# Patch embedding, random-feature attention and a GELU feed-forward block

A Trainium2 kernel in raw Bass, and a series of changes to it. Each change is traced through the code, then its result is given.

The kernel embeds 64 images in 18 tiles of 128 patches, runs attention over 16 groups of four images, and ends with a feed-forward block over 17 row blocks of 256. Each engine has its own instruction stream: the sync engine issues the DMAs, the tensor engine multiplies into PSUM, scalar and vector split values into high and low parts and apply functions, and gpsimd prepares constants, weights and small sums. The embedding uses three input buffers and a ring of three result slots; attention and feed-forward run as software pipelines whose loops unroll two cycles. Buffers are reused across phases, for example `kp_all` and `qp` first hold raw weights. Semaphore counts order everything: each DMA adds 16, a compute step that others wait for adds 1, and a wait names the total that its data stands for.

## The inputs

The reference program's inputs, by name, type and shape:

~~~text
x: float32 [64, 96, 96, 3]
txt: float32 [64, 32, 192]
L0_tok_W: float32 [768, 192]
L0_tok_b: float32 [192]
L0_attn_Wq: float32 [192, 192]
L0_attn_Wk: float32 [192, 192]
L0_attn_Wv: float32 [192, 192]
L0_attn_Wo: float32 [192, 192]
L0_attn_proj: float32 [64, 16]
L0_ffn_in_weight: float32 [768, 192]
L0_ffn_in_bias: float32 [768]
L0_ffn_out_weight: float32 [768, 192]
~~~

## The kernel

This version passes the check below. Parts that the changes do not touch are left out, as marked.

~~~python
from contextlib import ExitStack
import numpy as np
import concourse.bass as bass
from concourse import mybir
from concourse.alu_op_type import AluOpType as ALU
F32 = mybir.dt.float32
F32R = mybir.dt.float32r
ACT = mybir.ActivationFunctionType
AX_X = mybir.AxisListType.X
P = 128
IMAGES, SIDE, CHANNELS, PATCH = 64, 96, 3, 16
GRID = SIDE // PATCH
PATCHES = GRID * GRID
TEXT = 32
SEQ = PATCHES + TEXT
DIM, HEADS = 192, 12
DH = DIM // HEADS
FEAT = 64
PATCH_DIM = PATCH * PATCH * CHANNELS
KC = PATCH_DIM // P
HID = 768
HC = HID // P
LN_EPS = 1e-5
KERNEL_EPS = 1e-4
REST = DIM - P
PAIRS = HEADS // 2
HALF = DIM // 2
VW = DH + 1
QUAD = 32
G = 4
GROUPS = IMAGES // G
GT = G * SEQ
EMB_TILES = IMAGES * PATCHES // P
SUB = 2
LOADS = 3
BODY = SUB * LOADS
ROUNDS = EMB_TILES // BODY
RING = 3
FT = 256
F_ITERS = IMAGES * SEQ // FT
TT = FT // P
def split_passes(hi0, lo0, hi1, lo1, x_hi0, x_lo0, x_st1):
    return [(hi0, x_hi0), (lo0, x_hi0), (hi0, x_lo0), (hi1, x_st1), (lo1, x_st1[0:REST])]
def since(value):
    return max(value, 0) if isinstance(value, int) else value
class Weights:
    def __init__(self, nc, ctx):
        def sb(name, shape, dt=F32):
            return ctx.enter_context(nc.sbuf_tensor(name, shape, dt))
        self.w0_hi = sb("w0_hi", [P, 4 * DIM], F32R)
        self.w0_lo = sb("w0_lo", [P, 4 * DIM], F32R)
        self.w1_hi = sb("w1_hi", [P, 4 * DIM], F32R)
        self.w1_lo = sb("w1_lo", [P, 4 * DIM], F32R)
        self.proj_st = sb("proj_st", [3 * QUAD, P], F32R)
        self.sel = sb("sel", [P, HEADS * FEAT], F32R)
        self.diag_w = sb("diag_w", [HALF, QUAD])
        self.ident = sb("ident", [P, P])
        self.w1a_hi = sb("w1a_hi", [P, HID], F32R)
        self.w1a_lo = sb("w1a_lo", [P, HID], F32R)
        self.w1b_hi = sb("w1b_hi", [P, HID], F32R)
        self.w1b_lo = sb("w1b_lo", [P, HID], F32R)
        self.w2_parts = sb("w2_parts", [P, HC, 2, DIM], F32R)
        self.b1 = sb("b1_sb", [P, HC])
class Embedding:
    def __init__(self, nc, ctx, raw, acc, x_tiles, tok_w, tok_b, patches):
        def sb(name, shape, dt=F32):
            return ctx.enter_context(nc.sbuf_tensor(name, shape, dt))
        def sem(name):
            return ctx.enter_context(nc.semaphore(name))
        self.nc, self.raw, self.acc = nc, raw, acc
        self.x_tiles, self.tok_w, self.tok_b, self.patches = x_tiles, tok_w, tok_b, patches
        self.w_raw = sb("emb_w_raw", [P, KC, DIM])
        self.w_parts = sb("emb_w_parts", [P, KC, 2, DIM], F32R)
        self.bias = sb("emb_bias", [P, DIM])
        self.x_hi = sb("emb_x_hi", [P, RING, KC, P], F32R)
        self.x_lo = sb("emb_x_lo", [P, RING, KC, P], F32R)
        self.part = sb("emb_part", [P, RING, DIM])
        self.emb = sb("emb_out", [P, RING, DIM])
        self.tok_w_in = sem("emb_tok_w_in")
        self.loaded = [sem(f"emb_loaded{s}") for s in range(LOADS)]
        self.w_split = sem("emb_w_split")
        self.hi_done = sem("emb_hi_done")
        self.lo_done = sem("emb_lo_done")
        self.mm_done = sem("emb_mm_done")
        self.part_done = sem("emb_part_done")
        self.out_done = sem("emb_out_done")
        self.stored = [sem(f"emb_stored{s}") for s in range(RING)]
    def sync_first(self, sp):
        def load(n):
            sp.dma_start(self.raw[n], self.x_tiles[n]).then_inc(self.loaded[n], 16)
        load(0)
        sp.dma_start(self.w_raw[:], self.tok_w.rearrange("(c p) n -> p c n", p=P)).then_inc(self.tok_w_in, 16)
        sp.dma_start(self.bias[:], self.tok_b.unsqueeze(0).to_broadcast([P, DIM])).then_inc(self.tok_w_in, 16)
        for n in range(1, LOADS):
            load(n)
    def sync_tile(self, sp, r, u, more=True):
        t = r * BODY + u
        if u % SUB == 0 and more:
            k = u // SUB
            sp.wait_ge(self.lo_done, t + SUB)
            sp.dma_start(self.raw[k], self.x_tiles[bass.ds(r * LOADS + (k + LOADS), 1)].squeeze(0)
                         ).then_inc(self.loaded[k], 16)
        sp.wait_ge(self.out_done, t + 1)
        sp.dma_start(self.patches[bass.ds(t * P, P), :], self.emb[:, u % RING]).then_inc(self.stored[u % RING], 16)
    def scalar_tile(self, act, r, u):
        t = r * BODY + u
        n, s = u // SUB, u % SUB
        if s == 0:
            act.wait_ge(self.loaded[n], 16 * (r + 1))
        act.wait_ge(self.mm_done, since(t - RING + 1))
        self.nc.scalar.activation(self.x_hi[:, u % RING], self.raw[n][:, :, s * P:(s + 1) * P],
                                  ACT.Copy).then_inc(self.hi_done, 1)
    def vector_first(self, dve):
        dve.wait_ge(self.tok_w_in, 32)
        self.nc.vector.tensor_copy(self.w_parts[:, :, 0], self.w_raw[:]).then_inc(self.w_split, 1)
        dve.wait_ge(self.w_split, 1)
        self.nc.vector.tensor_tensor(self.w_parts[:, :, 1], self.w_raw[:], self.w_parts[:, :, 0].bitcast(F32),
                                     ALU.subtract).then_inc(self.w_split, 1)
    def vector_finish(self, dve, r, u):
        t, s = r * BODY + u, u % RING
        dve.wait_ge(self.mm_done, t + 1)
        dve.wait_ge(self.out_done, since(t - RING + 1))
        self.nc.vector.tensor_tensor(self.part[:, s], self.acc[s][:, DIM:2 * DIM], self.bias[:],
                                     ALU.add).then_inc(self.part_done, 1)
        dve.wait_ge(self.part_done, t + 1)
        dve.wait_ge(self.stored[s], 16 * (r * (BODY // RING) + u // RING))
        self.nc.vector.tensor_tensor(self.emb[:, s], self.acc[s][:, 0:DIM], self.part[:, s],
                                     ALU.add).then_inc(self.out_done, 1)
    def vector_tile(self, dve, r, u):
        t = r * BODY + u
        n, s = u // SUB, u % SUB
        dve.wait_ge(self.hi_done, t + 1)
        dve.wait_ge(self.mm_done, since(t - RING + 1))
        self.nc.vector.tensor_tensor(self.x_lo[:, u % RING], self.raw[n][:, :, s * P:(s + 1) * P],
                                     self.x_hi[:, u % RING].bitcast(F32), ALU.subtract).then_inc(self.lo_done, 1)
        if u > 0:
            self.vector_finish(dve, r, u - 1)
        elif not isinstance(r, int) or r > 0:
            self.vector_finish(dve, r - 1, BODY - 1)
    def tensor_tile(self, pe, r, u):
        t, s = r * BODY + u, u % RING
        pe.wait_ge(self.lo_done, t + 1)
        pe.wait_ge(self.out_done, since(t - RING + 1))
        for c in range(KC):
            self.nc.tensor.matmul(self.acc[s][:, 0:2 * DIM], self.x_hi[:, s, c],
                                  self.w_parts[:, c].rearrange("p k n -> p (k n)"),
                                  start=(c == 0), stop=False, skip_group_check=True)
            last = self.nc.tensor.matmul(self.acc[s][:, 0:DIM], self.x_lo[:, s, c], self.w_parts[:, c, 0],
                                         start=False, stop=(c == KC - 1), skip_group_check=True)
        last.then_inc(self.mm_done, 1)
    def rounds(self, eng, tile, between=lambda: None):
        for u in range(BODY):
            tile(eng, 0, u)
        between()
        with eng.Fori(1, ROUNDS - 1) as r:
            for u in range(BODY):
                tile(eng, r, u)
class FeedForward:
    def __init__(self, nc, ctx, w, e, banks, mixed, mixed_stored, out):
        def sb(name, shape, dt=F32):
            return ctx.enter_context(nc.sbuf_tensor(name, shape, dt))
        def sem(name):
            return ctx.enter_context(nc.semaphore(name))
        def cut(buffer, *sizes):
            letters = " ".join("abcd"[:len(buffer.shape) - 1])
            flat = buffer.rearrange(f"p {letters} -> p ({letters})")
            ends = np.cumsum(sizes)
            return [flat[:, int(end - size):int(end)] for size, end in zip(sizes, ends)]
        def rows(piece):
            return piece.rearrange("p (b d) -> p b d", b=TT)
# ... lines 171 to 213 left out
    def rows(self, dram, g):
        return dram[bass.ds(g * FT, FT), :].rearrange("(a p) d -> p a d", p=P)
    def pipeline(self, eng, cycle):
        def single(i):
            cycle(eng, i, i % 2, [0 <= i + d < F_ITERS for d in (-2, -1, 0, 1, 2)])
        single(2)
        with eng.Fori(3, F_ITERS - 3, 2) as i:
            cycle(eng, i, 1, [True] * 5)
            cycle(eng, i + 1, 0, [True] * 5)
        for i in range(F_ITERS - 2, F_ITERS + 2):
            single(i)
    def load(self, sp, g, par):
        if isinstance(g, int) and g < GROUPS:
            sp.wait_ge(self.mixed_stored, 16 * (g + 1))
        sp.wait_ge(self.xn_ready, since(TT * g))
        sp.dma_start(self.h_in[par][:], self.rows(self.rows_in, g)).then_inc(self.h_loaded, 16)
    def load_residual(self, sp, g):
        sp.wait_ge(self.part_ready, since(TT * g))
        sp.dma_start(self.h_res[:], self.rows(self.rows_in, g)).then_inc(self.res_loaded, 16)
# ... lines 233 to 239 left out
    def transposed_hi(self, act, g, par):
        act.wait_ge(self.up_mm, since(HC * (g - 1)))
        act.wait_ge(self.x_transposed, 2 * g + 1)
        self.nc.scalar.activation(self.xt0[par][:, 0], self.tr[0][:, 0:FT], ACT.Copy).then_inc(self.xt_hi, 1)
        act.wait_ge(self.x_transposed, 2 * g + 2)
        self.nc.scalar.activation(self.xt1[par][0:REST], self.tr[1][0:REST, 0:FT], ACT.Copy).then_inc(self.xt_hi, 1)
    def take_moments(self, dve, g, par):
        dve.wait_ge(self.h_loaded, 16 * (g + 1))
        for b in range(TT):
            self.nc.vector.bn_stats(self.bn_st[:, b], self.h_in[par][:, b]).then_inc(self.stats, 1)
        dve.wait_ge(self.stats, TT * (g + 1))
        self.nc.vector.memset(self.carrier[:], 0.0)
        for b in range(TT):
            self.nc.vector.bn_aggr(self.bn_mv[par][:, b], self.bn_st[:, b]).then_inc(self.moments, 1)
    def norm(self, dve, g, par):
        dve.wait_ge(self.rstd_ready, g + 1)
        dve.wait_ge(self.x_transposed, since(2 * g))
        for b in range(TT):
            self.nc.vector.tensor_scalar(self.xn[:, b], self.h_in[par][:, b], self.bn_mv[par][:, b, 0:1],
                                         self.rstd[:, b:b + 1], ALU.subtract, ALU.mult).then_inc(self.xn_ready, 1)
    def transposed_lo(self, dve, g, par):
        dve.wait_ge(self.xt_hi, 2 * g + 1)
        self.nc.vector.tensor_tensor(self.xt0[par][:, 1], self.tr[0][:, 0:FT], self.xt0[par][:, 0].bitcast(F32),
                                ALU.subtract).then_inc(self.xt_lo, 1)
        dve.wait_ge(self.xt_hi, 2 * g + 2)
        self.nc.vector.tensor_tensor(self.xt1[par][REST:P], self.tr[1][0:REST, 0:FT], self.xt1[par][0:REST].bitcast(F32),
                                ALU.subtract).then_inc(self.xt_lo, 1)
    def residual(self, dve, g, par):
# ... lines 268 to 278 left out
    def transpose_x(self, pe, g):
        pe.wait_ge(self.xn_ready, TT * (g + 1))
        pe.wait_ge(self.xt_lo, since(2 * g))
        for cols, bank in ((slice(0, P), self.tr[0]), (slice(P, DIM), self.tr[1][0:REST])):
            for b in range(TT):
                last = self.nc.tensor.transpose(bank[:, b * P:(b + 1) * P], self.xn[:, b, cols], self.w.ident[:])
            last.then_inc(self.x_transposed, 1)
    def up_chunk(self, pe, g, par, c):
# ... lines 287 to 290 left out
        s = slice(c * P, (c + 1) * P)
        ps5 = split_passes(self.w.w1a_hi[:, s], self.w.w1a_lo[:, s], self.w.w1b_hi[:, s], self.w.w1b_lo[0:REST, s],
                           self.xt0[par][:, 0], self.xt0[par][:, 1], self.xt1[par][:])
        for n, (wt, x) in enumerate(ps5):
# ... lines 295 to 308 left out
    def gelu(self, act, g, c, prev):
        bank = self.up[c % 2][:, 0:FT]
        act.wait_ge(self.up_mm, HC * g + c + 1)
        if prev:
            act.wait_ge(self.hid_lo_ready, HC * (g - 1) + c + 1)
        self.nc.scalar.activation(self.hid[:, c], bank, ACT.Gelu, bias=self.w.b1[:, c:c + 1]
                                  ).then_inc(self.gelu_done, 1)
        if prev:
            act.wait_ge(self.down_mm, HC * (g - 1) + c + 1)
        self.nc.scalar.activation(self.hid_hi[:, c], bank, ACT.Gelu, bias=self.w.b1[:, c:c + 1]
                                  ).then_inc(self.hid_hi_ready, 1)
    def hidden_lo(self, dve, g, c, prev):
        dve.wait_ge(self.hid_hi_ready, HC * g + c + 1)
        if prev:
            dve.wait_ge(self.down_mm, HC * (g - 1) + c + 1)
        self.nc.vector.tensor_tensor(self.hid_lo[:, c], self.hid[:, c], self.hid_hi[:, c].bitcast(F32),
                                     ALU.subtract).then_inc(self.hid_lo_ready, 1)
    def sync_cycle(self, sp, i, par, exists):
        prev2, prev, cur, nxt, nxt2 = exists
        if nxt2:
            self.load(sp, i + 2, par)
        if prev:
            self.load_residual(sp, i - 1)
# ... lines 332 to 334 left out
    def gpsimd_cycle(self, pool, i, par, exists):
        prev2, prev, cur, nxt, nxt2 = exists
        if nxt2:
            self.root(pool, i + 2, par)
    def scalar_cycle(self, act, i, par, exists):
        prev2, prev, cur, nxt, nxt2 = exists
        if cur:
            for c in range(HC):
                self.gelu(act, i, c, prev)
                if c == 2 and nxt:
                    self.transposed_hi(act, i + 1, 1 - par)
    def vector_cycle(self, dve, i, par, exists):
# ... lines 347 to 351 left out
        if cur:
            for c in range(HC):
                self.hidden_lo(dve, i, c, prev)
                if c == 2 and nxt:
                    self.transposed_lo(dve, i + 1, 1 - par)
                if c == 3 and nxt2:
                    self.take_moments(dve, i + 2, par)
    def tensor_cycle(self, pe, i, par, exists):
        prev2, prev, cur, nxt, nxt2 = exists
        for c in range(HC):
            if cur:
                self.up_chunk(pe, i, par, c)
            if prev:
                self.down_chunk(pe, i - 1, 1 - par, c)
            if c == 2 and nxt:
                self.transpose_x(pe, i + 1)
def all_phases(nc, w, x_tiles, tok_w, tok_b, w_all, proj_t, w1_t, b1, w2, txt, patches, mixed, out):
    with ExitStack() as ctx:
        def sb(name, shape, dt=F32):
            return ctx.enter_context(nc.sbuf_tensor(name, shape, dt))
        def ps(name, shape):
            return ctx.enter_context(nc.psum_tensor(name, shape, F32))
        def sem(name):
            return ctx.enter_context(nc.semaphore(name))
# ... lines 376 to 410 left out
        wide = ps("wide", [P, 4, 512])
        w0_raw, w1_raw, w1a_raw, w1b_raw = (kp_all[:, b] for b in range(G))
        w2_raw = qp[:].rearrange("p q t -> p (q t)")[:, 0:HC * DIM].rearrange("p (c n) -> p c n", c=HC)
        raw = [sb(f"emb_raw{n}", [P, KC, SUB * P])[:] for n in range(LOADS)]
        proj_raw = sb("proj_raw", [QUAD, P])
        proj_sc = sb("proj_sc", [QUAD, P])
        sel_raw = sb("sel_raw", [QUAD, HEADS // 2 * FEAT])
        e = Embedding(nc, ctx, raw, [wide[:, s] for s in range(RING)], x_tiles, tok_w, tok_b, patches)
        const_pool = sem("const_pool")
        proj_cleared = sem("proj_cleared")
        const_ready = sem("const_ready")
        att_raw_in = sem("att_raw_in")
        ffn_raw_in = sem("ffn_raw_in")
        att_weights = sem("att_weights")
        ffn_weights = sem("ffn_weights")
# ... lines 426 to 473 left out
        def tok(b):
            return slice(b * SEQ, (b + 1) * SEQ)
        def passes(c0, c1, x0, x1, t):
            return split_passes(w.w0_hi[:, c0:c1], w.w0_lo[:, c0:c1], w.w1_hi[:, c0:c1], w.w1_lo[0:REST, c0:c1],
                                x0[:, 0, t], x0[:, 1, t], x1[:, t])
        OUTPUT_BANKS = (2, 3, 0, 1)
        LAST_OUTPUT_BANKS = (2, 3, 2, 3)
        def feature_banks(b):
            return (wide[0:SEQ, 2:4], wide[0:SEQ, 0:2], pj_banks[0:SEQ], wide[0:SEQ, 2:4])[b][:, :, 0:3 * P]
        LOOP_FROM, LOOP_TO = 3, GROUPS - 3
        def pipeline(eng, emit):
            def single(i):
                emit(i, i % 2, [0 <= i + d < GROUPS for d in (-2, -1, 0, 1, 2)])
            for i in range(LOOP_FROM):
                single(i)
            with eng.Fori(LOOP_FROM, LOOP_TO - 1, 2) as i:
                emit(i, LOOP_FROM % 2, [True] * 5)
                emit(i + 1, (LOOP_FROM + 1) % 2, [True] * 5)
            for i in range(LOOP_TO, GROUPS):
                single(i)
        patch_rows = patches.rearrange("(b n) d -> b n d", n=PATCHES)
        @block.sync
        def _(sp):
            def load_tokens(g, dst, done):
                sp.dma_start(dst[0:PATCHES], patch_rows[bass.ds(g * G, G)].rearrange("b s d -> s b d")
                             ).then_inc(done, 16)
                sp.dma_start(dst[PATCHES:SEQ], txt[bass.ds(g * G, G)].rearrange("b s d -> s b d")
                             ).then_inc(done, 16)
            def load(g):
                sp.wait_ge(xn_ready, since(G * g))
                load_tokens(g, h_in, h_loaded)
            def load_residual(g):
                sp.wait_ge(res_ready, since(G * g))
                load_tokens(g, h_res, res_loaded)
            def store(g):
                sp.wait_ge(res_ready, G * (g + 1))
                sp.dma_start(mixed[bass.ds(g * G, G)].rearrange("b s d -> s b d"), h_out[:]).then_inc(h_stored, 16)
            def stack_up(g, par):
                sp.wait_ge(fq_mm, since(PAIRS * (g - 1)))
                sp.wait_ge(qk_hi_ready, 4 * (g + 1))
                for j in range(3):
                    for row in (0, 2):
                        sp.dma_start(stack[par][row * QUAD:(row + 1) * QUAD, j].bitcast(F32),
                                     qk_hi[j * QUAD:(j + 1) * QUAD].bitcast(F32)).then_inc(stacked, 16)
                sp.wait_ge(qk_lo_ready, 4 * (g + 1))
                for j in range(3):
                    sp.dma_start(stack[par][QUAD:2 * QUAD, j].bitcast(F32),
                                 qk_lo[j * QUAD:(j + 1) * QUAD].bitcast(F32)).then_inc(stacked, 16)
            e.sync_first(sp)
            sp.dma_start(w0_raw, w_all[0:P, :]).then_inc(att_raw_in, 16)
            sp.dma_start(w1_raw[0:REST], w_all[P:DIM, :]).then_inc(att_raw_in, 16)
            sp.dma_start(w1_raw[REST:P], w_all[P:DIM, :]).then_inc(att_raw_in, 16)
            sp.wait_ge(proj_cleared, 1)
            for r in range(2):
                sp.dma_start(proj_raw[r * DH:(r + 1) * DH, r * FEAT:(r + 1) * FEAT], proj_t).then_inc(att_raw_in, 16)
            sp.dma_start(w1a_raw, w1_t[0:P, :]).then_inc(ffn_raw_in, 16)
            sp.dma_start(w1b_raw[0:REST], w1_t[P:DIM, :]).then_inc(ffn_raw_in, 16)
            sp.dma_start(w1b_raw[REST:P], w1_t[P:DIM, :]).then_inc(ffn_raw_in, 16)
            sp.dma_start(w.b1[:], b1).then_inc(ffn_raw_in, 16)
            sp.dma_start(w2_raw, w2.rearrange("(c p) n -> p c n", p=P)).then_inc(ffn_raw_in, 16)
            def first_group():
                for s in range(2):
                    sp.wait_ge(e.stored[s], 16)
                load(0)
            e.rounds(sp, e.sync_tile, first_group)
            for u in range(BODY):
                e.sync_tile(sp, ROUNDS - 1, u, False)
                if u == 1:
                    load(1)
                if u == 4:
                    stack_up(0, 0)
            for s in range(RING):
                sp.wait_ge(e.stored[s], 16 * EMB_TILES // RING)
            load_residual(0)
            def emit(i, par, exists):
                prev2, prev, cur, nxt, nxt2 = exists
                if nxt2:
                    load(i + 2)
                elif nxt:
                    f.load(sp, 0, 0)
                if prev2:
                    store(i - 2)
                    load_residual(i - 1)
                if nxt:
                    stack_up(i + 1, 1 - par)
            pipeline(sp, emit)
            f.load(sp, 1, 1)
            f.load_residual(sp, 0)
            store(GROUPS - 2)
            load_residual(GROUPS - 1)
            f.load(sp, 2, 0)
            f.load(sp, 3, 1)
            store(GROUPS - 1)
            sp.wait_ge(h_stored, 16 * GROUPS)
            f.pipeline(sp, f.sync_cycle)
            sp.wait_ge(f.stored, 16 * F_ITERS)
        @block.gpsimd
        def _(pool):
            nc.gpsimd.memset(pow_tile[:], -0.5).then_inc(const_pool, 1)
            nc.gpsimd.memset(f.pow_tile[:], -0.5).then_inc(const_pool, 1)
            nc.gpsimd.memset(f.ln_eps[:], LN_EPS).then_inc(const_pool, 1)
            nc.gpsimd.memset(ln_eps[:], LN_EPS).then_inc(const_pool, 1)
            nc.gpsimd.memset(eps_tile[:], KERNEL_EPS).then_inc(const_pool, 1)
            for s in range(2):
                nc.gpsimd.memset(v_aug[s][:], 1.0).then_inc(const_pool, 1)
            nc.gpsimd.memset(bounds[:], 0.0).then_inc(const_pool, 1)
            nc.gpsimd.memset(context[:], 0.0).then_inc(const_pool, 1)
            nc.gpsimd.memset(proj_raw[:], 0.0).then_inc(proj_cleared, 1)
            steps = {}
            def chained(done, ins):
                steps[done] = steps.get(done, 0) + 1
                ins.then_inc(done, 1)
                pool.wait_ge(done, steps[done])
            chained(const_ready, nc.gpsimd.memset(w.ident[:], 1.0))
            chained(const_ready, nc.gpsimd.memset(sel_raw[:], -1.0))
            chained(const_ready, nc.gpsimd.memset(w.sel[:].bitcast(F32), 0.0))
# ... lines 590 to 616 left out
            def root(g):
                pool.wait_ge(moments, G * (g + 1))
                pool.wait_ge(xn_ready, since(G * g))
                nc.gpsimd.tensor_tensor(var_eps[:], bn_mv[:, :, 1], ln_eps[:], ALU.add).then_inc(var_ready, 1)
                pool.wait_ge(var_ready, g + 1)
                nc.gpsimd.tensor_tensor(rstd[:], var_eps[:], pow_tile[:], ALU.pow).then_inc(rstd_ready, 1)
            pool.wait_ge(const_pool, 9)
            root(0)
            pool.wait_ge(ffn_raw_in, 16 * 5)
            splits = ((w1a_raw, w.w1a_hi[:], w.w1a_lo[:]), (w1b_raw, w.w1b_hi[:], w.w1b_lo[:]),
                      (w2_raw, w.w2_parts[:, :, 0], w.w2_parts[:, :, 1]))
            for value, hi, lo in splits:
                chained(ffn_weights, nc.gpsimd.tensor_copy(hi, value))
                chained(ffn_weights, nc.gpsimd.tensor_tensor(lo, value, hi.bitcast(F32), ALU.subtract))
            root(1)
            def emit(i, par, exists):
# ... lines 633 to 637 left out
                if cur:
                    for b in (2, 3):
                        pool.wait_ge(kp_exp, G * i + b + 1)
                        nc.gpsimd.tensor_tensor(kp[:, b], kp[:, b],
                                                eps_tile[0:SEQ].to_broadcast([SEQ, HEADS * FEAT]),
                                                ALU.add).then_inc(kp23_ready, 1)
                    for p in range(PAIRS):
                        pool.wait_ge(qp_exp, PAIRS * i + p + 1)
                        nc.gpsimd.tensor_tensor(qp[:, p], qp[:, p], eps_tile[:].to_broadcast([P, GT]),
                                                ALU.add).then_inc(qp_ready, 1)
            pipeline(pool, emit)
# ... lines 649 to 652 left out
        def _(act):
            def transposed_hi(g):
                act.wait_ge(v_mm, since(G * g))
                act.wait_ge(x_transposed, 2 * g + 1)
                nc.scalar.activation(xt0[:, 0], pj[1][:, 0:GT], ACT.Copy).then_inc(xt_hi, 1)
                act.wait_ge(x_transposed, 2 * g + 2)
                nc.scalar.activation(xt1[0:REST], pj[0][0:REST, 0:GT], ACT.Copy).then_inc(xt_hi, 1)
            def qk_parts(g, par, chunks):
                if chunks[0] == 0:
# ... lines 662 to 669 left out
            def exp_k(g):
                act.wait_ge(ctx_mm, since(G * g))
                for b in range(G):
                    act.wait_ge(fk_mm, G * g + b + 1)
                    nc.scalar.activation(kp[:, b].rearrange("p (a c) -> p a c", a=2), feature_banks(b),
                                         ACT.Exp).then_inc(kp_exp, 1)
            def exp_q(g, pairs):
                act.wait_ge(att_mm, since(G * g))
                for p in pairs:
                    act.wait_ge(fq_mm, PAIRS * g + p + 1)
                    nc.scalar.activation(qp[:, p], wide[:, p % 4, 0:GT], ACT.Exp).then_inc(qp_exp, 1)
# ... lines 681 to 698 left out
            def output_hi(g):
                act.wait_ge(wo_mm, since(G * g))
                act.wait_ge(o_transposed, 2 * g + 1)
                nc.scalar.activation(ot0[:, 0], pj[1][:, 0:GT], ACT.Copy).then_inc(ot_hi, 1)
                act.wait_ge(o_transposed, 2 * g + 2)
                nc.scalar.activation(ot1[0:REST], pj[0][0:REST, 0:GT], ACT.Copy).then_inc(ot_hi, 1)
            e.rounds(act, e.scalar_tile)
            for u in range(BODY):
                e.scalar_tile(act, ROUNDS - 1, u)
# ... lines 708 to 754 left out
        def _(dve):
            def take_moments(g):
                dve.wait_ge(h_loaded, 32 * (g + 1))
                for b in range(G):
                    nc.vector.bn_stats(bn_st[:, b], h_in[:, b]).then_inc(stats, 1)
                dve.wait_ge(stats, G * (g + 1))
                nc.vector.memset(carrier[:], 0.0)
                for b in range(G):
                    nc.vector.bn_aggr(bn_mv[:, b], bn_st[:, b]).then_inc(moments, 1)
            def norm(g):
                dve.wait_ge(rstd_ready, g + 1)
                dve.wait_ge(x_transposed, since(2 * g))
                for b in range(G):
                    nc.vector.tensor_scalar(xn[:, b], h_in[:, b], bn_mv[:, b, 0:1], rstd[:, b:b + 1],
                                            ALU.subtract, ALU.mult).then_inc(xn_ready, 1)
            def transposed_lo(g):
                dve.wait_ge(xt_hi, 2 * g + 1)
                nc.vector.tensor_tensor(xt0[:, 1], pj[1][:, 0:GT], xt0[:, 0].bitcast(F32),
                                        ALU.subtract).then_inc(xt_lo, 1)
                dve.wait_ge(xt_hi, 2 * g + 2)
                nc.vector.tensor_tensor(xt1[REST:P], pj[0][0:REST, 0:GT], xt1[0:REST].bitcast(F32),
                                        ALU.subtract).then_inc(xt_lo, 1)
            def qk_rests(g, chunks):
                for c in chunks:
                    dve.wait_ge(qk_sq_ready, 4 * g + c + 1)
                    nc.vector.tensor_tensor(qk_lo[:, c], pj[c % 2][0:HALF, 0:GT],
                                            qk_hi[:, c].bitcast(F32), ALU.subtract).then_inc(qk_lo_ready, 1)
# ... lines 782 to 791 left out
            def bound_of_k(g):
# ... lines 793 to 799 left out
                nc.vector.tensor_tensor(bound_k[:],
                                        wide[2 * QUAD:P, 0, 0:GT].rearrange("p (b s) -> p b s", b=G),
                                        stab_k[2 * QUAD:P].unsqueeze(2).to_broadcast([FEAT, G, SEQ]),
                                        ALU.add).then_inc(bound_k_ready, 1)
                flat = bound_k[:].rearrange("p b s -> p (b s)")
# ... lines 805 to 810 left out
            def bound_of_q(g):
                dve.wait_ge(fq_mm, since(PAIRS * g))
                nc.vector.tensor_copy(nb_q[0:FEAT], wide[0:FEAT, 0, 0:GT]).then_inc(nbq_hi, 1)
                dve.wait_ge(nbq_hi, g + 1)
                nc.vector.tensor_tensor(nb_q[FEAT:P], wide[0:FEAT, 0, 0:GT], nb_q[0:FEAT].bitcast(F32),
                                        ALU.subtract).then_inc(nbq_ready, 1)
            def add_eps(g):
                for b in range(2):
                    dve.wait_ge(kp_exp, G * g + b + 1)
                    nc.vector.tensor_scalar(kp[:, b], kp[:, b], KERNEL_EPS, None, ALU.add).then_inc(kp01_ready, 1)
            def divide(g):
# ... lines 822 to 828 left out
                for n in range(G):
                    dve.wait_ge(den_ready, 2 * g + 1 + n // 2)
                    nc.vector.tensor_tensor(attn[:, n].rearrange("p (h d) -> p h d", h=HEADS),
                                            sums[n // 2][:, n % 2, :, 0:DH],
                                            den[:, n].unsqueeze(2).to_broadcast([SEQ, HEADS, DH]),
                                            ALU.mult).then_inc(attn_ready, 1)
            def output_lo(g):
                dve.wait_ge(wo_mm, since(G * g))
                dve.wait_ge(ot_hi, 2 * g + 1)
                nc.vector.tensor_tensor(ot0[:, 1], pj[1][:, 0:GT], ot0[:, 0].bitcast(F32),
                                        ALU.subtract).then_inc(ot_lo, 1)
                dve.wait_ge(ot_hi, 2 * g + 2)
                nc.vector.tensor_tensor(ot1[REST:P], pj[0][0:REST, 0:GT], ot1[0:REST].bitcast(F32),
                                        ALU.subtract).then_inc(ot_lo, 1)
            def residual(g, banks):
# ... lines 844 to 849 left out
            e.vector_first(dve)
            e.rounds(dve, e.vector_tile)
            take_moments(0)
            for u in range(BODY):
# ... lines 854 to 864 left out
            def emit(i, par, exists):
# ... lines 866 to 871 left out
                    residual(i - 2, OUTPUT_BANKS)
                if cur:
                    maxima(i, 0)
                    maxima(i, 1)
                    maxima(i, 2)
                if nxt:
                    transposed_lo(i + 1)
                elif cur:
                    f.norm(dve, 0, 0)
                if cur:
                    maxima(i, 3)
                if nxt:
                    qk_rests(i + 1, (0, 1))
                elif cur:
                    f.transposed_lo(dve, 0, 0)
                if cur:
                    bound_of_k(i)
                    bound_of_q(i)
                if nxt:
                    qk_rests(i + 1, (2, 3))
                if prev:
                    divide(i - 1)
                if cur:
                    add_eps(i)
                if nxt2:
                    take_moments(i + 2)
                if prev:
                    output_lo(i - 1)
                if not nxt:
                    f.take_moments(dve, 1, 1)
            pipeline(dve, emit)
            g = GROUPS - 1
            f.norm(dve, 1, 1)
            f.hidden_lo(dve, 0, 0, False)
            residual(g - 1, LAST_OUTPUT_BANKS)
            for c in (1, 2, 3):
                f.hidden_lo(dve, 0, c, False)
            f.transposed_lo(dve, 1, 1)
            f.take_moments(dve, 2, 0)
            divide(g)
            f.hidden_lo(dve, 0, 4, False)
            f.hidden_lo(dve, 0, 5, False)
            output_lo(g)
            f.norm(dve, 2, 0)
            for c in range(HC):
                f.hidden_lo(dve, 1, c, True)
                if c == 1:
                    residual(g, LAST_OUTPUT_BANKS)
                if c == 3:
                    f.transposed_lo(dve, 2, 0)
                    f.take_moments(dve, 3, 1)
            f.pipeline(dve, f.vector_cycle)
        @block.tensor
        def _(pe):
            def transpose_x(g):
                pe.wait_ge(xn_ready, G * (g + 1))
                pe.wait_ge(v_ready, since(G * g))
                for cols, out in ((slice(0, P), pj[1]), (slice(P, DIM), pj[0][0:REST])):
                    for b in range(G):
                        last = nc.tensor.transpose(out[:, tok(b)], xn[:, b, cols], w.ident[0:SEQ, 0:SEQ])
                    last.then_inc(x_transposed, 1)
# ... lines 933 to 951 left out
            def context_of(g, par, b, pairs=range(PAIRS)):
                if b < 2:
                    pe.wait_ge(kp01_ready, 2 * g + b + 1)
                    if b == 0:
                        pe.wait_ge(attn_ready, since(G * g))
                else:
                    pe.wait_ge(kp23_ready, 2 * g + b - 1)
                for p in pairs:
                    o = (b % 2) * PAIRS * 2 * VW + p * 2 * VW
                    last = nc.tensor.matmul(
                        tr[b // 2][:, o:o + 2 * VW], kp[:, b, p * P:(p + 1) * P],
                        v_aug[par][:, b, 2 * p:2 * p + 2].rearrange("p h d -> p (h d)"), start=True, stop=True)
                if pairs[-1] == PAIRS - 1:
                    last.then_inc(ctx_mm, 1)
            def attend(g, b):
                if b == 0:
                    pe.wait_ge(qp_ready, PAIRS * (g + 1))
                if b % 2 == 0:
                    pe.wait_ge(ctx_ready, 4 * g + b + 2)
                for p in range(PAIRS):
                    o = (b % 2) * PAIRS * 2 * VW + p * 2 * VW
                    last = nc.tensor.matmul(tr[b // 2][0:SEQ, o:o + 2 * VW],
                                            qp[:, p, tok(b)], context[:, b, p], start=True, stop=True)
                last.then_inc(att_mm, 1)
            def transpose_o(g):
                pe.wait_ge(attn_ready, G * (g + 1))
                for cols, out in ((slice(0, P), pj[1]), (slice(P, DIM), pj[0][0:REST])):
                    for b in range(G):
                        last = nc.tensor.transpose(out[:, tok(b)], attn[:, b, cols], w.ident[0:SEQ, 0:SEQ])
                    last.then_inc(o_transposed, 1)
            def dash(g, par, b):
                for t in range(2):
                    if b:
                        pe.wait_ge(maxed, 8 * g + 2 * (b - 1) + t + 1)
                    for p in range(PAIRS):
                        c, j = 2 * t + p // 3, p % 3
                        last = nc.tensor.matmul(wide[0:SEQ, c, j * P:(j + 1) * P],
                                                stack[par][:, j, c, tok(b)], w.proj_st[:], start=True, stop=True)
                    last.then_inc(dash_mm, 1)
# ... lines 991 to 1011 left out
            def features_k(g, par, nxt):
                for b in range(G):
                    if b == 0:
                        pe.wait_ge(nbk_ready, g + 1)
                    if b == 1:
                        pe.wait_ge(nbq_ready, g + 1)
                    if b == 2 and nxt:
                        pe.wait_ge(qk_lo_ready, 4 * (g + 2))
                    if b == 2 and not nxt:
                        pe.wait_ge(f.xt_lo, 2)
                    if b == 3:
# ... lines 1023 to 1043 left out
            pe.wait_ge(e.w_split, 2)
            e.rounds(pe, e.tensor_tile)
            for u in range(BODY):
                e.tensor_tile(pe, ROUNDS - 1, u)
# ... lines 1048 to 1056 left out
            def emit(i, par, exists):
                prev2, prev, cur, nxt, nxt2 = exists
                for n in range(2):
                    if prev:
                        context_of(i - 1, 1 - par, n)
                    if prev2:
                        for b in (2 * n, 2 * n + 1):
                            pe.wait_ge(qp_exp, since(PAIRS * (i - 1) + b + 3))
                            output(i - 2, b, OUTPUT_BANKS[b])
                if cur:
                    values(i, 0)
                    values(i, 1)
                    pe.wait_ge(stacked, 16 * 9 * (i + 1))
                    if prev2:
                        pe.wait_ge(res_ready, since(G * (i - 1)))
                    elif prev:
                        pe.wait_ge(qp_exp, since(PAIRS * i))
                    dash(i, par, 0)
                if prev:
                    context_of(i - 1, 1 - par, 2)
                if cur:
                    values(i, 2)
                    dash(i, par, 1)
                if prev:
                    context_of(i - 1, 1 - par, 3, (0, 1, 2))
                    attend(i - 1, 0)
                if cur:
                    values(i, 3)
                    dash(i, par, 2)
                if prev:
                    context_of(i - 1, 1 - par, 3, (3, 4, 5))
                    attend(i - 1, 1)
                if nxt:
                    transpose_x(i + 1)
                if cur:
                    dash(i, par, 3)
                if nxt:
                    project_qk(i + 1, (0, 1))
                elif cur:
                    pe.wait_ge(v_ready, G * GROUPS)
                    f.transpose_x(pe, 0)
                if cur:
                    diag_of(i, par)
                    transpose_bounds(i)
                if nxt:
                    project_qk(i + 1, (2, 3))
                if prev:
                    attend(i - 1, 2)
                    attend(i - 1, 3)
                if cur:
                    features_k(i, par, nxt)
                    features_q(i, par, (0, 1))
                if prev:
                    if cur:
                        pe.wait_ge(kp_exp, G * i + 3)
                    transpose_o(i - 1)
                if cur:
                    features_q(i, par, (2, 3, 4, 5))
            pipeline(pe, emit)
            g, par = GROUPS - 1, (GROUPS - 1) % 2
            pe.wait_ge(ffn_weights, 6)
            pe.wait_ge(qp_exp, PAIRS * GROUPS)
            f.up_chunk(pe, 0, 0, 0)
            context_of(g, par, 0)
# ... lines 1121 to 1133 left out
            for b in range(G):
                attend(g, b)
            f.up_chunk(pe, 0, 0, 4)
            f.up_chunk(pe, 0, 0, 5)
# ... lines 1138 to 1152 left out
def build_program(nc, x_tiles, txt, tok_w, tok_b, w_all, proj_t, w1_t, b1, w2, out):
    patches = nc.dram_tensor("patches", (IMAGES * PATCHES, DIM), F32, kind="Internal").ap()
    mixed = nc.dram_tensor("mixed", (IMAGES, SEQ, DIM), F32, kind="Internal").ap()
    with ExitStack() as ctx:
        w = Weights(nc, ctx)
        all_phases(nc, w, x_tiles, tok_w, tok_b, w_all, proj_t, w1_t, b1, w2, txt, patches, mixed, out)
def kernel(**inputs):
    import concourse.bacc as bacc
# ... lines 1161 to 1164 left out
    layout = {
        "x_tiles": x,
        "txt_in": a["txt"],
        "tok_w": a["L0_tok_W"],
        "tok_b": a["L0_tok_b"],
        "w_all": np.concatenate([a["L0_attn_Wq"], a["L0_attn_Wk"], a["L0_attn_Wv"], a["L0_attn_Wo"]], axis=1),
        "proj_t": a["L0_attn_proj"].T,
        "w1_t": a["L0_ffn_in_weight"].T,
        "b1": a["L0_ffn_in_bias"].reshape(HC, P).T,
        "w2": a["L0_ffn_out_weight"],
    }
    nc = bacc.Bacc("TRN2", target_bir_lowering=False, num_devices=1)
    arrays, args = {}, []
    for name, value in layout.items():
        arrays[name] = np.ascontiguousarray(value)
        args.append(nc.dram_tensor(name, arrays[name].shape, F32, kind="ExternalInput").ap())
    out = nc.dram_tensor("out", (IMAGES, SEQ, DIM), F32, kind="ExternalOutput").ap()
# ... lines 1182 to 1185 left out
~~~

## The check

Each version is built for the chip and then run in the instruction-level simulator with its race detector on. The run must end, and the outputs must be finite and agree with the reference within bounds. A version can fail by a data race (a PSUM bank conflict among them), a semaphore race, a deadlock, NaN or inf, wrong values, a read of memory that it has not written, or a refusal by the build. The simulator fills memory that was never written with NaN and refuses most reads of bytes that still belong to an earlier tile.

## Change 1, to the kernel above

~~~diff
--- before.py
+++ after.py
@@ -77,6 +77,7 @@
         self.part = sb("emb_part", [P, RING, DIM])
         self.emb = sb("emb_out", [P, RING, DIM])
         self.tok_w_in = sem("emb_tok_w_in")
+        self.tok_b_in = sem("emb_tok_b_in")
         self.loaded = [sem(f"emb_loaded{s}") for s in range(LOADS)]
         self.w_split = sem("emb_w_split")
         self.hi_done = sem("emb_hi_done")
@@ -88,9 +89,9 @@
     def sync_first(self, sp):
         def load(n):
             sp.dma_start(self.raw[n], self.x_tiles[n]).then_inc(self.loaded[n], 16)
+        sp.dma_start(self.w_raw[:], self.tok_w.rearrange("(c p) n -> p c n", p=P)).then_inc(self.tok_w_in, 16)
         load(0)
-        sp.dma_start(self.w_raw[:], self.tok_w.rearrange("(c p) n -> p c n", p=P)).then_inc(self.tok_w_in, 16)
-        sp.dma_start(self.bias[:], self.tok_b.unsqueeze(0).to_broadcast([P, DIM])).then_inc(self.tok_w_in, 16)
+        sp.dma_start(self.bias[:], self.tok_b.unsqueeze(0).to_broadcast([P, DIM])).then_inc(self.tok_b_in, 16)
         for n in range(1, LOADS):
             load(n)
     def sync_tile(self, sp, r, u, more=True):
@@ -111,11 +112,12 @@
         self.nc.scalar.activation(self.x_hi[:, u % RING], self.raw[n][:, :, s * P:(s + 1) * P],
                                   ACT.Copy).then_inc(self.hi_done, 1)
     def vector_first(self, dve):
-        dve.wait_ge(self.tok_w_in, 32)
+        dve.wait_ge(self.tok_w_in, 16)
         self.nc.vector.tensor_copy(self.w_parts[:, :, 0], self.w_raw[:]).then_inc(self.w_split, 1)
         dve.wait_ge(self.w_split, 1)
         self.nc.vector.tensor_tensor(self.w_parts[:, :, 1], self.w_raw[:], self.w_parts[:, :, 0].bitcast(F32),
                                      ALU.subtract).then_inc(self.w_split, 1)
+        dve.wait_ge(self.tok_b_in, 16)
     def vector_finish(self, dve, r, u):
         t, s = r * BODY + u, u % RING
         dve.wait_ge(self.mm_done, t + 1)
@@ -535,6 +537,11 @@
                 for s in range(2):
                     sp.wait_ge(e.stored[s], 16)
                 load(0)
+                sp.dma_start(w1a_raw, w1_t[0:P, :]).then_inc(ffn_raw_in, 16)
+                sp.dma_start(w1b_raw[0:REST], w1_t[P:DIM, :]).then_inc(ffn_raw_in, 16)
+                sp.dma_start(w1b_raw[REST:P], w1_t[P:DIM, :]).then_inc(ffn_raw_in, 16)
+                sp.dma_start(w.b1[:], b1).then_inc(ffn_raw_in, 16)
+                sp.dma_start(w2_raw, w2.rearrange("(c p) n -> p c n", p=P)).then_inc(ffn_raw_in, 16)
             e.rounds(sp, e.sync_tile, first_group)
             for u in range(BODY):
                 e.sync_tile(sp, ROUNDS - 1, u, False)
@@ -1085,9 +1092,10 @@
                     dash(i, par, 2)
                 if prev:
                     context_of(i - 1, 1 - par, 3, (3, 4, 5))
-                    attend(i - 1, 1)
                 if nxt:
                     transpose_x(i + 1)
+                if prev:
+                    attend(i - 1, 1)
                 if cur:
                     dash(i, par, 3)
                 if nxt:
~~~

The change gives the bias load its own semaphore, issues the `w_raw` load first, adds five feed-forward weight loads to `first_group`, and places `attend(i - 1, 1)` after `transpose_x(i + 1)`. Two things are to be checked: whether every load into `w1a_raw`, `w1b_raw` and `w2_raw` is ordered against the gpsimd splits behind `ffn_raw_in`, and whether the tensor engine's waits can all be met in the new order.

`sync_first` adds 16 to `tok_w_in` for `w_raw` and 16 to `tok_b_in` for `bias`, and `vector_first` waits for each. The five feed-forward loads run in the preamble and again in `first_group`, so `ffn_raw_in` ends at 160. Gpsimd waits for `16 * 5` only after `root(0)`, which needs `moments` from `take_moments(0)`, behind `e.rounds(dve, e.vector_tile)`. There `vector_finish(dve, 1, 3)` waits for `stored[0]` at 48, the store of tile 6, issued after `first_group`. The Trainium skill (DMA: Bandwidth & Descriptors) states that a semaphore increment lands after every earlier write of its SDMA engine. These transfers of 64 or 128 rows use all 16 engines, so all ten loads have landed before the splits. The repeats are issued behind `e.stored[0]` at 16, a store issued after the preamble loads, so the two sets of writes are ordered as well.

`attend(i - 1, 1)` meets neither `if b == 0:` nor `if b % 2 == 0:`, so it waits for nothing. `transpose_x(i + 1)` needs `xn_ready` from `norm(i + 1)`, which waits for the previous cycle's `x_transposed`, and `v_ready` for `values(i, 0)` to `values(i, 3)`, issued earlier. `exp_q` asks `att_mm` for 4i, which includes attends 2 and 3, issued behind the transposes anyway.

Verdict: it passes the check.

Result: the version passed the check.

## Change 2, on top of change 1

~~~diff
--- before.py
+++ after.py
@@ -528,11 +528,6 @@
             sp.wait_ge(proj_cleared, 1)
             for r in range(2):
                 sp.dma_start(proj_raw[r * DH:(r + 1) * DH, r * FEAT:(r + 1) * FEAT], proj_t).then_inc(att_raw_in, 16)
-            sp.dma_start(w1a_raw, w1_t[0:P, :]).then_inc(ffn_raw_in, 16)
-            sp.dma_start(w1b_raw[0:REST], w1_t[P:DIM, :]).then_inc(ffn_raw_in, 16)
-            sp.dma_start(w1b_raw[REST:P], w1_t[P:DIM, :]).then_inc(ffn_raw_in, 16)
-            sp.dma_start(w.b1[:], b1).then_inc(ffn_raw_in, 16)
-            sp.dma_start(w2_raw, w2.rearrange("(c p) n -> p c n", p=P)).then_inc(ffn_raw_in, 16)
             def first_group():
                 for s in range(2):
                     sp.wait_ge(e.stored[s], 16)
@@ -1092,10 +1087,9 @@
                     dash(i, par, 2)
                 if prev:
                     context_of(i - 1, 1 - par, 3, (3, 4, 5))
+                    attend(i - 1, 1)
                 if nxt:
                     transpose_x(i + 1)
-                if prev:
-                    attend(i - 1, 1)
                 if cur:
                     dash(i, par, 3)
                 if nxt:
~~~

The change removes the five feed-forward weight loads issued before `first_group`, keeps those inside it, and places `attend(i - 1, 1)` before `transpose_x(i + 1)`. Two things are to be checked: whether the loads that remain bring `ffn_raw_in` to the `16 * 5` that gpsimd awaits before its splits, and whether the waits of `attend` and `transpose_x` can all be met in this order.

`first_group` issues five loads that end in `.then_inc(ffn_raw_in, 16)`: `w1a_raw`, the two halves of `w1b_raw`, `w.b1` and `w2_raw`. `rounds` calls `between()` once, so the total is 5 × 16 = 80. Its gates are `e.stored[0]` and `e.stored[1]` at 16, from stores of round 0, and `load(0)` with `xn_ready` at 0; none of them needs a gpsimd split. Gpsimd's wait for `16 * 5` equals the full sum, which is reached only when every engine of every load has finished. The splits therefore read complete weights, and the wait can be met.

On the tensor engine `attend(i - 1, 0)` waits for `qp_ready` at 6i, supplied by gpsimd's cycle i - 1, and for `ctx_ready` at 4(i - 1) + 2, whose two `context_of` calls are issued earlier. `attend(i - 1, 1)` meets neither `if b == 0:` nor `if b % 2 == 0:` and adds no wait. `transpose_x(i + 1)` needs `v_ready` at 4(i + 1), after `values(i, 0)` to `values(i, 3)` have been issued, and `xn_ready` from `norm(i + 1)`, which waits for `x_transposed` of `transpose_x(i)`, a cycle earlier. No circle closes.

Verdict: it passes the check.

Result: the version passed the check.

## Change 3, on top of change 2

~~~diff
--- before.py
+++ after.py
@@ -532,12 +532,18 @@
                 for s in range(2):
                     sp.wait_ge(e.stored[s], 16)
                 load(0)
-                sp.dma_start(w1a_raw, w1_t[0:P, :]).then_inc(ffn_raw_in, 16)
-                sp.dma_start(w1b_raw[0:REST], w1_t[P:DIM, :]).then_inc(ffn_raw_in, 16)
-                sp.dma_start(w1b_raw[REST:P], w1_t[P:DIM, :]).then_inc(ffn_raw_in, 16)
-                sp.dma_start(w.b1[:], b1).then_inc(ffn_raw_in, 16)
-                sp.dma_start(w2_raw, w2.rearrange("(c p) n -> p c n", p=P)).then_inc(ffn_raw_in, 16)
-            e.rounds(sp, e.sync_tile, first_group)
+            def tile_and_weights(sp, r, u):
+                e.sync_tile(sp, r, u)
+                first = isinstance(r, int) and r == 0
+                if first and u == 1:
+                    sp.dma_start(w1a_raw, w1_t[0:P, :]).then_inc(ffn_raw_in, 16)
+                if first and u == 3:
+                    sp.dma_start(w1b_raw[0:REST], w1_t[P:DIM, :]).then_inc(ffn_raw_in, 16)
+                    sp.dma_start(w1b_raw[REST:P], w1_t[P:DIM, :]).then_inc(ffn_raw_in, 16)
+                if first and u == 5:
+                    sp.dma_start(w.b1[:], b1).then_inc(ffn_raw_in, 16)
+                    sp.dma_start(w2_raw, w2.rearrange("(c p) n -> p c n", p=P)).then_inc(ffn_raw_in, 16)
+            e.rounds(sp, tile_and_weights, first_group)
             for u in range(BODY):
                 e.sync_tile(sp, ROUNDS - 1, u, False)
                 if u == 1:
@@ -1087,9 +1093,10 @@
                     dash(i, par, 2)
                 if prev:
                     context_of(i - 1, 1 - par, 3, (3, 4, 5))
-                    attend(i - 1, 1)
                 if nxt:
                     transpose_x(i + 1)
+                if prev:
+                    attend(i - 1, 1)
                 if cur:
                     dash(i, par, 3)
                 if nxt:
~~~

The change spreads the five feed-forward weight loads over tiles 1, 3 and 5 of round 0, and places `attend(i - 1, 1)` after `transpose_x(i + 1)`. Two things are to be checked: whether `tile_and_weights` issues each load exactly once, so that `ffn_raw_in` at `16 * 5` covers all five, and whether the waits of `transpose_x` and `attend` can all be met in the new order.

`first` requires `r == 0`. `rounds` passes 0 once for each of six `u`, its `Fori` starts at 1, and the last round calls `e.sync_tile` directly. So `w1a_raw` is loaded at `u == 1`, the two halves of `w1b_raw` at 3, `w.b1` and `w2_raw` at 5: five loads, 5 × 16 = 80. The sync engine reaches them after `out_done` at 2, 4 and 6, which embedding work supplies, and they precede `load(0)` in `first_group`. Gpsimd's wait for `16 * 5` stands after `root(0)`, which itself needs `load(0)` through `moments`. The full sum is reached only when every engine of all five loads has finished, so the splits read landed weights.

`transpose_x(i + 1)` needs `xn_ready` at 4(i + 2) from `norm(i + 1)`, which waits for `x_transposed` of `transpose_x(i)`, and `v_ready` at 4(i + 1), after `values(i, 0)` to `values(i, 3)` are issued. `attend(i - 1, 1)` meets neither `if b == 0:` nor `if b % 2 == 0:` and waits for nothing. `exp_q` asks `att_mm` for 4i, which takes in attends 2 and 3, behind the transposes already. Every wait can be met.

Verdict: it passes the check.

Result: the version passed the check.
